# A change to a kernel

A Trainium2 kernel in raw Bass. Each change is traced through the code before it is run; then its result is given, and at the end why.

## The inputs

From the reference program:

~~~python
kernel_name = 'mk_early_fusion_d1_tok_img1024_r4_ef8edb'
~~~

The reference program's inputs, by name, type and shape:

~~~text
x: float32 [8, 3, 96, 96]
txt: float32 [8, 128, 256]
L0_tok_W: float32 [256, 768]
L0_tok_b: float32 [256]
L0_tok_pos_embd: float32 [1, 36, 256]
L0_attn_Wq: float32 [256, 256]
L0_attn_bq: float32 [256]
L0_attn_Wk: float32 [256, 256]
L0_attn_bk: float32 [256]
L0_attn_Wv: float32 [256, 256]
L0_attn_bv: float32 [256]
L0_attn_Wo: float32 [256, 256]
L0_attn_bo: float32 [256]
L0_attn_Wqs: float32 [3, 16]
L0_attn_bqs: float32 [3]
L0_attn_Wks: float32 [3, 16]
L0_attn_bks: float32 [3]
L0_attn_Wvs: float32 [3, 16]
L0_attn_bvs: float32 [3]
L0_attn_temp: float32 []
L0_ffn_Wg: float32 [256, 8]
L0_ffn_bg: float32 [8]
L0_ffn_W1: float32 [8, 256, 1024]
L0_ffn_b1: float32 [8, 1024]
L0_ffn_W2: float32 [8, 1024, 256]
L0_ffn_b2: float32 [8, 256]
~~~

## The kernel

This version passes the check below. Parts that the changes do not touch are left out, as marked.

~~~python
from contextlib import ExitStack
import numpy as np
import concourse.bass as bass
from concourse import mybir
F32 = mybir.dt.float32
F32R = mybir.dt.float32r
I32 = mybir.dt.int32
ACT = mybir.ActivationFunctionType
ALU = mybir.AluOpType
AX = mybir.AxisListType
B, NIMG, NTXT, D, H, HD = 8, 36, 128, 256, 16, 16
PATCH, CH, IMG = 16, 3, 96
PD = CH * PATCH * PATCH
T = NIMG + NTXT
C = T // 2
NBLK = 2 * B
NTOK = B * T
E, HID = 8, 1024
P = 128
SLOTS = 128
TILES = (NTOK - E) // SLOTS + E
G = 4
DC = D // P
KC = PD // P
HC = HID // P
EB = 3
EPS = 1e-5
CONST = {}
SMALL = {}
def _columns(table, *items):
    at = 0
    for name, width in items:
        table[name] = (at, at + width)
        at += width
    return at
CONST_W = _columns(CONST, ("ident", P), ("before", P), ("iota", P), ("sel", G * P), ("restart", P),
                   ("tile_start", 32), ("full", P), ("tokid", NBLK), ("backward", E))
SMALL_W = _columns(SMALL, ("bq", 2), ("bk", 2), ("bv", 2), ("bk_rows", G), ("bqs_rows", 1),
                   ("bks_rows", 1), ("bvs_rows", 1), ("temp", 1), ("b1", E * HC), ("wg", DC * E))
def host_constants():
    c = np.zeros((P, CONST_W), np.float32)
    def put(name, value):
        a, b = CONST[name]
        c[:value.shape[0], a:b] = value.reshape(value.shape[0], b - a)
    put("ident", np.eye(P, dtype=np.float32))
    put("before", np.triu(np.ones((P, P), np.float32), 1))
    put("iota", np.tile(np.arange(P, dtype=np.float32), (P, 1)))
# ... lines 48 to 57 left out
    put("tile_start", np.tile(SLOTS * np.arange(32, dtype=np.float32), (P, 1)))
# ... lines 59 to 61 left out
    put("backward", np.tile(E - np.arange(E, dtype=np.float32), (P, 1)))
    return c
def program(nc, patches, tok_wt, tok_b, pos3, txt, const, small, wq, wk, wv, wk_pad, wv_t, wo_t, wo_pad, mq, ma, mb,
            bo, bg, w1, w2, b2, out):
    x2_dram = nc.dram_tensor("normed_rows", [NTOK + 1, D], F32).ap()
    h2_dram = nc.dram_tensor("residual_rows", [NTOK + 1, D], F32).ap()
    out_rows = out.rearrange("b t d -> (b t) d")
    with ExitStack() as ctx:
        def sb(name, shape, dt=F32, scope=ctx):
            return scope.enter_context(nc.sbuf_tensor(name, shape, dt))
        def sem(name):
            return ctx.enter_context(nc.semaphore(name))
        bank = [ctx.enter_context(nc.psum_tensor(f"bank{i}", [P, 512], F32)) for i in range(8)]
# ... lines 75 to 99 left out
        with ExitStack() as at:
            wqh, wql = (sb(n, [P, DC, 512], F32R, at) for n in ("wqh", "wql"))
            wkh, wkl = (sb(n, [P, DC, 512], F32R, at) for n in ("wkh", "wkl"))
            wch, wcl = (sb(n, [P, DC, 2, P], F32R, at) for n in ("wch", "wcl"))
# ... lines 104 to 106 left out
            qbias = sb("qbias", [P, G], F32, at)
            cbias = sb("cbias", [P, 2], F32, at)
            obias = sb("obias", [C, D], F32, at)
            xhat = sb("xhat", [P, 2, D], F32, at)
            xth, xtl = (sb(n, [P, DC, T], F32R, at) for n in ("xth", "xtl"))
            crossa = sb("crossa", [P, T], F32, at)
            prod = sb("prod", [P, T], F32, at)
            prodh, prodl = (sb(n, [P, T], F32R, at) for n in ("prodh", "prodl"))
            qh, ql = (sb(n, [P, 2, G, T], F32R, at) for n in ("qh", "ql"))
            kh, kl = (sb(n, [P, G, T], F32R, at) for n in ("kh", "kl"))
            kbh, kbl = (sb(n, [P, 2, G, 4, T], F32R, at) for n in ("kbh", "kbl"))
            V = sb("V", [P, 2, 2, H, 32], F32, at)
            mx = sb("mx", [C, 8, 2, 2], F32, at)
            pr = sb("pr", [P, 4, 2, 2, T], F32, at)
            prt = sb("prt", [P, 4, 2, T], F32, at)
            den = sb("den", [P, T], F32, at)
            rden = sb("rden", [P, T], F32, at)
            AO = sb("AO", [P, G, T], F32, at)
# ... lines 125 to 138 left out
        earlier = sb("earlier", [C, E, NBLK])
# ... lines 140 to 162 left out
        Y = sb("Y", [P, D])
        def con(name, rows=P):
            a, b = CONST[name]
            return cst[0:rows, a:b]
        def smal(name):
            a, b = SMALL[name]
            return sml[:, a:b]
        ident = con("ident")
# ... lines 171 to 177 left out
        parts_hi, parts_done = sem("parts_hi"), sem("parts_done")
        xhat_ok = sem("xhat_ok")
        xt_ps, xth_ok, xtl_ok = sem("xt_ps"), sem("xth_ok"), sem("xtl_ok")
        cr_ps, cra_ok, prod_ok, prodh_ok, prods_ok = (sem(n) for n in ("cr_ps", "cra_ok", "prod_ok", "prodh_ok", "prods_ok"))
        q_ps, qh_ok, ql_ok = sem("q_ps"), sem("qh_ok"), sem("ql_ok")
        k_ps, kh_ok, kl_ok = sem("k_ps"), sem("kh_ok"), sem("kl_ok")
        v_ps, v_ok = sem("v_ps"), sem("v_ok")
        kb_ok = [sem("kb_ok0"), sem("kb_ok1")]
        s_ps, mx_ok, sub_ok, exp_ok = sem("s_ps"), sem("mx_ok"), sem("sub_ok"), sem("exp_ok")
        t_ps, prt_ok, pv_ps = sem("t_ps"), sem("prt_ok"), sem("pv_ps")
        den_ok, rden_ok, ao_ok = sem("den_ok"), sem("rden_ok"), sem("ao_ok")
# ... lines 189 to 197 left out
        NW = 11
        PARTS = [(0, 80), (80, C)]
        def first(b):
            return isinstance(b, int) and b == 0
        def few(b):
            return isinstance(b, int) and b < 2
        def kb_count(b, u):
            return 64 * (b - u) + 128
        block = ctx.enter_context(nc.Block())
        @block.sync
        def _(sp):
# ... lines 209 to 234 left out
            def k_blocks(pb, u):
                sp.wait_ge(kh_ok, 2 * pb + 2)
                for j in range(4):
                    sp.dma_start(kbh[32 * j:32 * j + 32, u, :, j, :].bitcast(F32),
                                 kh[32 * j:32 * j + 32, :, :].bitcast(F32)).then_inc(kb_ok[u], 16)
                sp.wait_ge(kl_ok, 2 * pb + 2)
                for j in range(4):
                    sp.dma_start(kbl[32 * j:32 * j + 32, u, :, j, :].bitcast(F32),
                                 kl[32 * j:32 * j + 32, :, :].bitcast(F32)).then_inc(kb_ok[u], 16)
            sp.wait_ge(pads_zero, 1)
            k_blocks(0, 0)
# ... lines 246 to 268 left out
        def _(pe):
# ... lines 270 to 296 left out
            last.then_inc(fold_ps, 1)
            def passes(out_ap, w_hi, w_lo, x_hi, x_lo, more=False):
                terms = [(w, x, d) for w, x in ((w_hi, x_hi), (w_lo, x_hi), (w_hi, x_lo)) for d in range(DC)]
                for n, (w, x, d) in enumerate(terms):
                    last = mm(out_ap, w(d), x(d), start=(n == 0), stop=(not more and n == len(terms) - 1))
                return last
            def turn_x(pb):
                pe.wait_ge(xhat_ok, pb + 1)
                if not first(pb):
                    pe.wait_ge(kl_ok, 2 * pb)
                for c in range(2):
                    for d in range(DC):
                        last = nc.tensor.transpose(bank[6][:, P * (2 * d + c):P * (2 * d + c) + P],
                                                   xhat[:, c, P * d:P * d + P], ident)
                last.then_inc(xt_ps, 1)
            def cross_operands(pb):
                pe.wait_ge(xtl_ok, pb + 1)
                if not first(pb):
                    pe.wait_ge(v_ok, pb)
                for x in range(2):
                    last = passes(bank[7][:, T * x:T * x + T], lambda d: wch[:, d, x, :], lambda d: wcl[:, d, x, :],
                                  lambda d: xth[:, d, :], lambda d: xtl[:, d, :])
                last.then_inc(cr_ps, 1)
            def out_projection(ob):
                pe.wait_ge(ao_ok, G * ob + G)
                for c in range(2):
                    for g in range(G):
                        last = mm(bank[6][0:C, D * c:D * c + D], AO[:, g, C * c:C * c + C], wo_s[:, g, :],
                                  start=(g == 0), stop=(g == G - 1))
                last.then_inc(o_ps, 1)
            def q_groups(pb, half):
                if half == 0:
                    pe.wait_ge(prod_ok, pb + 1)
                elif not few(pb):
                    pe.wait_ge(h_ok, pb - 1)
                for x in range(2):
                    g = 2 * half + x
                    last = passes(bank[7 - half][:, T * x:T * x + T], lambda d: wqh[:, d, P * g:P * g + P],
                                  lambda d: wql[:, d, P * g:P * g + P], lambda d: xth[:, d, :], lambda d: xtl[:, d, :])
                last.then_inc(q_ps, 1)
            def k_groups(pb, half):
                pe.wait_ge(ql_ok, 2 * pb + half + 1)
                if half == 0:
                    pe.wait_ge(prods_ok, pb + 1)
                for x in range(2):
                    g = 2 * half + x
                    o = bank[7 - half][:, T * x:T * x + T]
                    passes(o, lambda d: wkh[:, d, P * g:P * g + P], lambda d: wkl[:, d, P * g:P * g + P],
                           lambda d: xth[:, d, :], lambda d: xtl[:, d, :], more=True)
                    mm(o, sel_r[:, g, :], prodh[:, :], start=False, stop=False)
                    last = mm(o, sel_r[:, g, :], prodl[:, :], start=False, stop=True)
                last.then_inc(k_ps, 1)
            def v_rows(pb):
                pe.wait_ge(kl_ok, 2 * pb + 1)
                for c in range(2):
                    last = passes(bank[7][0:C, D * c:D * c + D], lambda d: xth[:, d, C * c:C * c + C],
                                  lambda d: xtl[:, d, C * c:C * c + C], lambda d: wvh[:, d, :], lambda d: wvl[:, d, :])
                last.then_inc(v_ps, 1)
            def piece(k, pb):
                if k == 0:
                    turn_x(pb)
                elif k == 1:
                    cross_operands(pb)
                elif k == 2:
                    if not few(pb):
                        out_projection(pb - 2)
                elif k in (3, 4):
                    q_groups(pb, k - 3)
                elif k in (5, 6):
                    k_groups(pb, k - 5)
                else:
                    v_rows(pb)
            def scores(b, u, p):
                if p == 0:
                    pe.wait_ge(kb_ok[u], kb_count(b, u))
                g, j = p // 2, 2 * (p % 2)
                for c in range(2):
                    if not (isinstance(b, int) and b == 0 and p == 0):
                        pe.wait_ge(sub_ok, 16 * b + 2 * p + c - 1)
                    for n, (q, kb) in enumerate(((qh, kbh), (ql, kbh), (qh, kbl))):
                        last = mm(bank[c][0:C, 0:2 * T], q[:, u, g, C * c:C * c + C], kb[:, u, g, j:j + 2, :],
                                  start=(n == 0), stop=(n == 2))
                    last.then_inc(s_ps, 1)
            def turn_probs(b, h):
                p = h // 2
                if h % 2 == 0:
                    pe.wait_ge(exp_ok, 8 * b + p + 1)
                if not (isinstance(b, int) and b == 0 and h < 2):
                    pe.wait_ge(prt_ok, 16 * b + h - 1)
                for k in range(2):
                    for c in range(2):
                        at_ = P * (2 * k + c)
                        last = nc.tensor.transpose(bank[2 + h % 2][0:C, at_:at_ + P],
                                                   pr[:, p % 4, c, h % 2, C * k:C * k + C], ident)
                last.then_inc(t_ps, 1)
            def weigh_values(b, u, h):
                g, j = h // 4, h % 4
                if h == 0:
                    pe.wait_ge(v_ok, b + 1)
                if j == 0 and not (isinstance(b, int) and b == 0 and g == 0):
                    pe.wait_ge(ao_ok, G * b + g)
                pe.wait_ge(prt_ok, 16 * b + h + 1)
                for k in range(2):
                    last = mm(bank[4][32 * j:32 * j + 32, 0:T], V[:, u, k, h, :], prt[:, h % 4, k, :],
                              start=(k == 0), stop=(k == 1))
                last.then_inc(pv_ps, 1)
            def batch(b, u, project=True):
                for s in range(11):
                    if s < 8:
                        scores(b, u, s)
                        if project:
                            piece(s, b + 1)
                        elif s == 2:
                            pe.wait_ge(kl_ok, 2 * B)
                            out_projection(b - 1)
                    if 2 <= s < 10:
                        turn_probs(b, 2 * (s - 2))
                        turn_probs(b, 2 * (s - 2) + 1)
                    if s >= 3:
                        weigh_values(b, u, 2 * (s - 3))
                        weigh_values(b, u, 2 * (s - 3) + 1)
            pe.wait_ge(parts_done, 1)
            pe.wait_ge(pads_zero, 1)
            for k in range(8):
# ... lines 421 to 426 left out
            pe.wait_ge(h_ok, B - 1)
            out_projection(B - 1)
            def turn_rows(q):
                pe.wait_ge(x2_ok, 2 * q + 2)
                if q >= 2:
                    pe.wait_ge(g_ok, q - 1)
                for x in range(2):
                    for d in range(DC):
                        n = 2 * x + d
                        last = nc.tensor.transpose(bank[q % 2][:, C * n:C * n + C], X2[:, 2 * q + x, P * d:P * d + P],
                                                   ident[0:C, 0:C])
                last.then_inc(g_ps, 1)
            def gate(q):
                pe.wait_ge(g_ok, q + 1)
                for x in range(2):
                    blk = 2 * q + x
                    for d in range(DC):
                        last = mm(bank[2][0:C, E * blk:E * blk + E], x2t[:, q % 2, 2 * x + d, :],
                                  smal("wg")[:, E * d:E * d + E], start=(d == 0), stop=(d == DC - 1))
                last.then_inc(lg_ps, 1)
# ... lines 447 to 453 left out
            mm(bank[3][0:C, 0:E * NBLK], con("full", C)[:, 0:C], earlier[:, :, :], start=False, stop=True)
            mm(bank[4][:, 0:E], con("full", C), upto[:, :, NBLK - 1], start=True, stop=True).then_inc(rank_ps, 1)
            pe.wait_ge(slots_hot, 1)
            for blk in range(NBLK):
# ... lines 458 to 460 left out
            def turn_tile(t):
                pe.wait_ge(gx_in, 16 * t + 16)
                for d in range(DC):
                    last = nc.tensor.transpose(bank[6][:, P * d:P * d + P], gx[:, P * d:P * d + P], ident)
                last.then_inc(tx_ps, 1)
            def first_product(t, e):
                pe.wait_ge(tx_ok, t + 1)
                for n in range(2):
                    for d in range(DC):
                        last = mm(bank[n][:, :], xt[:, d, :], W1s[:, bass.ds(e, 1), d, 512 * n:512 * n + 512],
                                  start=(d == 0), stop=(d == DC - 1))
                    last.then_inc(l1_ps, 1)
            def turn_hidden(t):
                pe.wait_ge(z_ok, 2 * t + 2)
                for k in range(HC):
                    last = nc.tensor.transpose(bank[2 + k // 4][:, P * (k % 4):P * (k % 4) + P], z[:, P * k:P * k + P], ident)
                    if k % 4 == 3:
                        last.then_inc(zt_ps, 1)
            def second_product(t, e):
                pe.wait_ge(silu_ok, HC * t + HC)
                if not first(t):
                    pe.wait_ge(y1_ok, t)
                for k in range(HC):
                    last = mm(bank[4][:, 0:D], ht[:, k, :], W2s[:, bass.ds(e, 1), k, :], start=(k == 0), stop=(k == HC - 1))
                last.then_inc(l2_ps, 1)
            def expert(t):
                return pe.value_load(et[0:1, bass.ds(t, 1)], min_val=0, max_val=E - 1)
# ... lines 488 to 504 left out
        def _(act):
            fn = nc.scalar.activation
            act.wait_ge(aggr_done, 1)
            fn(sd[:, :], mv[:, :, 1], ACT.Sqrt).then_inc(sd_done, 1)
            def high_x(pb):
                act.wait_ge(xt_ps, pb + 1)
                fn(xth[:, :, :].rearrange("p d (c t) -> p (d c) t", c=2),
                   bank[6][:, :].rearrange("p (n t) -> p n t", t=P)[:, :, 0:C], ACT.Copy).then_inc(xth_ok, 1)
            def cross_a(pb):
                act.wait_ge(cr_ps, pb + 1)
                fn(crossa[:, :], bank[7][:, 0:T], ACT.Identity, bias=cbias[:, 0:1]).then_inc(cra_ok, 1)
            def high_q(pb, u, half):
                act.wait_ge(q_ps, 2 * pb + half + 1)
                for x in range(2):
                    g = 2 * half + x
                    last = fn(qh[:, u, g, :], bank[7 - half][:, T * x:T * x + T], ACT.Identity, bias=qbias[:, g:g + 1])
                last.then_inc(qh_ok, 1)
            def high_k(pb, u, half):
                if half == 0 and not first(pb):
                    act.wait_ge(kb_ok[1 - u], kb_count(pb - 1, 1 - u))
                act.wait_ge(k_ps, 2 * pb + half + 1)
                for x in range(2):
                    g = 2 * half + x
                    last = fn(kh[:, g, :], bank[7 - half][:, T * x:T * x + T], ACT.Identity,
                              bias=smal("bk_rows")[:, g:g + 1])
                last.then_inc(kh_ok, 1)
            def values(pb, u):
                act.wait_ge(v_ps, pb + 1)
                fn(V[0:C, u, :, :, 0:HD], bank[7][0:C, :].rearrange("p (k h f) -> p k h f", k=2, h=H),
                   ACT.Copy).then_inc(v_ok, 1)
            def piece(k, pb, u):
                if k == 0:
                    high_x(pb)
                elif k == 1:
                    cross_a(pb)
                elif k in (3, 4):
                    high_q(pb, u, k - 3)
                elif k in (5, 6):
                    high_k(pb, u, k - 5)
                elif k == 7:
                    values(pb, u)
            def copy_turned(b, h):
                act.wait_ge(t_ps, 16 * b + h + 1)
                if not (isinstance(b, int) and b == 0 and h < 4):
                    act.wait_ge(pv_ps, 16 * b + h - 3)
                fn(prt[0:C, h % 4, :, :].rearrange("p k (c t) -> p (k c) t", c=2),
                   bank[2 + h % 2][0:C, :].rearrange("p (n t) -> p n t", t=P)[:, :, 0:C], ACT.Copy).then_inc(prt_ok, 1)
            def exps(b, p):
                act.wait_ge(sub_ok, 16 * b + 2 * p + 2)
                w = pr[0:C, p % 4, :, :, :]
                fn(w, w, ACT.Exp).then_inc(exp_ok, 1)
            def batch(b, u, project=True):
                for s in range(11):
                    if s < 8 and project:
                        piece(s, b + 1, 1 - u)
                    if 2 <= s < 10:
                        copy_turned(b, 2 * (s - 2))
                        copy_turned(b, 2 * (s - 2) + 1)
                    if s < 8:
                        exps(b, s)
            act.wait_ge(parts_done, 1)
            act.wait_ge(pads_zero, 1)
            for k in range(8):
                piece(k, 0, 0)
# ... lines 569 to 573 left out
            act.wait_ge(aggr_done, 2)
            fn(sd[:, :], mv[:, :, 1], ACT.Sqrt).then_inc(sd_done, 1)
            for q in range(NBLK // 2):
                act.wait_ge(g_ps, q + 1)
                if q >= 2:
                    act.wait_ge(lg_ps, q - 1)
                fn(x2t[:, q % 2, :, :], bank[q % 2][:, 0:4 * C].rearrange("p (n t) -> p n t", t=C),
                   ACT.Copy).then_inc(g_ok, 1)
            act.wait_ge(lgsub_ok, 1)
            fn(ex[:, :, :], ex[:, :, :], ACT.Exp).then_inc(ex_ok, 1)
            def copy_tile(t):
                act.wait_ge(tx_ps, t + 1)
                if not first(t):
                    act.wait_ge(l1_ps, 2 * t)
                fn(xt[:, :, :], bank[6][:, 0:D].rearrange("p (d t) -> p d t", t=P), ACT.Copy).then_inc(tx_ok, 1)
            def silu(t):
                act.wait_ge(b1_ok, t + 1)
                for k in range(HC):
                    if k % 4 == 0:
                        act.wait_ge(zt_ps, 2 * t + k // 4 + 1)
                    fn(ht[:, k, :], bank[2 + k // 4][:, P * (k % 4):P * (k % 4) + P], ACT.Silu,
                       bias=b1c[:, k:k + 1]).then_inc(silu_ok, 1)
            copy_tile(0)
            copy_tile(1)
# ... lines 598 to 603 left out
        def _(dve):
# ... lines 605 to 623 left out
            for d in range(DC):
                v.tensor_scalar(wqh[:, d, :], bank[3 + d][:, :], temp, None, ALU.mult).then_inc(parts_hi, 1)
            v.tensor_copy(wch[:, :, :, :], bank[5][:, :].rearrange("p (d x n) -> p d x n", d=DC, x=2)).then_inc(parts_hi, 1)
            v.tensor_scalar(qbias[:, :], bank[6][:, 0:G], smal("bqs_rows"), temp, ALU.add, ALU.mult)
            v.tensor_tensor(cbias[:, 0:1], bank[6][:, 4:5], smal("bks_rows"), ALU.add)
# ... lines 629 to 635 left out
            v.tensor_tensor(wcl[:, :, :, :], bank[5][:, :].rearrange("p (d x n) -> p d x n", d=DC, x=2),
                            wch[:, :, :, :].bitcast(F32), ALU.subtract).then_inc(parts_done, 1)
            def row_stats(round_):
                for blk in range(NBLK):
# ... lines 640 to 653 left out
            def normed(pb):
                if not first(pb):
                    dve.wait_ge(xt_ps, pb)
                for c in range(2):
                    blk = 2 * pb + c
                    last = v.tensor_scalar(xhat[0:C, c:c + 1, :], Hs[:, bass.ds(blk, 1), :], mv[:, bass.ds(blk, 1), 0],
                                           rstd[:, bass.ds(blk, 1)], ALU.subtract, ALU.mult)
                last.then_inc(xhat_ok, 1)
            def low_x(pb):
                dve.wait_ge(xth_ok, pb + 1)
                v.tensor_tensor(xtl[:, :, :].rearrange("p d (c t) -> p (d c) t", c=2),
                                bank[6][:, :].rearrange("p (n t) -> p n t", t=P)[:, :, 0:C],
                                xth[:, :, :].bitcast(F32).rearrange("p d (c t) -> p (d c) t", c=2),
                                ALU.subtract).then_inc(xtl_ok, 1)
            def cross_products(pb):
                dve.wait_ge(cra_ok, pb + 1)
                v.scalar_tensor_tensor(prod[:, :], bank[7][:, T:2 * T], cbias[:, 1:2], crossa[:, :],
                                       ALU.add, ALU.mult).then_inc(prod_ok, 1)
            def low_q(pb, u, half):
                dve.wait_ge(qh_ok, 2 * pb + half + 1)
                for x in range(2):
                    g = 2 * half + x
                    last = v.scalar_tensor_tensor(ql[:, u, g, :], bank[7 - half][:, T * x:T * x + T], qbias[:, g:g + 1],
                                                  qh[:, u, g, :].bitcast(F32), ALU.add, ALU.subtract)
                last.then_inc(ql_ok, 1)
            def low_k(pb, u, half):
                if half == 0 and not first(pb):
                    dve.wait_ge(kb_ok[1 - u], kb_count(pb - 1, 1 - u))
                dve.wait_ge(kh_ok, 2 * pb + half + 1)
                for x in range(2):
                    g = 2 * half + x
                    last = v.scalar_tensor_tensor(kl[:, g, :], bank[7 - half][:, T * x:T * x + T],
                                                  smal("bk_rows")[:, g:g + 1], kh[:, g, :].bitcast(F32),
                                                  ALU.add, ALU.subtract)
                last.then_inc(kl_ok, 1)
            def add_out(ob):
                dve.wait_ge(hb_ok, ob + 1)
                dve.wait_ge(o_ps, ob + 1)
                rows = Hs[:, bass.ds(2 * ob, 2), :]
                v.tensor_tensor(rows, bank[6][0:C, :].rearrange("p (c d) -> p c d", c=2), rows, ALU.add).then_inc(h_ok, 1)
            def piece(k, pb, u):
                if k == 0:
                    low_x(pb)
                elif k == 1:
                    cross_products(pb)
                elif k == 2:
                    if not few(pb):
                        add_out(pb - 2)
                elif k in (3, 4):
                    low_q(pb, u, k - 3)
                elif k in (5, 6):
                    low_k(pb, u, k - 5)
            def shift(b, p):
                for c in range(2):
                    n = 2 * p + c
                    sc = bank[c][0:C, 0:2 * T].rearrange("p (h t) -> p h t", h=2)
                    dve.wait_ge(s_ps, 16 * b + n + 1)
                    v.tensor_reduce(mx[:, p, c, :], sc, AX.X, ALU.max).then_inc(mx_ok, 1)
                    if c == 0 and not (isinstance(b, int) and b == 0 and p < 4):
                        dve.wait_ge(t_ps, 16 * b + 2 * p - 6)
                    dve.wait_ge(mx_ok, 16 * b + n + 1)
                    v.tensor_tensor(pr[0:C, p % 4, c, :, :], sc, mx[:, p, c, :].unsqueeze(2).to_broadcast([C, 2, T]),
                                    ALU.subtract).then_inc(sub_ok, 1)
            def normalise(b, g):
                dve.wait_ge(parts_done, 1)
                dve.wait_ge(pv_ps, 16 * b + 4 * g + 4)
                v.stream_shuffle(den[:, :], bank[4][:, 0:T], [16 + (i % 16) for i in range(32)]).then_inc(den_ok, 1)
                dve.wait_ge(den_ok, G * b + g + 1)
                v.reciprocal(rden[:, :], den[:, :]).then_inc(rden_ok, 1)
                if g == 0 and not first(b):
                    dve.wait_ge(o_ps, b)
                dve.wait_ge(rden_ok, G * b + g + 1)
                v.tensor_tensor(AO[:, g, :], bank[4][:, 0:T], rden[:, :], ALU.mult).then_inc(ao_ok, 1)
            def batch(b, u, project=True, norm_next=True):
                for s in range(11):
                    if s < 8 and project:
                        piece(s, b + 1, 1 - u)
                    if s == 2 and not project:
                        add_out(b - 1)
                    if s < 8:
                        shift(b, s)
                    if s == 6 and project and norm_next:
                        normed(b + 2)
                    if s >= 4 and s % 2 == 0:
                        normalise(b, (s - 4) // 2)
# ... lines 739 to 751 left out
            add_out(B - 1)
            count = [0]
            def link(ins):
                count[0] += 1
                ins.then_inc(dve_step, 1)
                dve.wait_ge(dve_step, count[0])
            dve.wait_ge(h_ok, B)
            row_stats(2)
            for blk in range(NBLK):
                v.tensor_scalar(X2[:, blk, :], Hs[:, blk, :], mv[:, blk, 0:1], rstd[:, blk:blk + 1],
                                ALU.subtract, ALU.mult).then_inc(x2_ok, 1)
            dve.wait_ge(ld_b2, 32)
            dve.wait_ge(lg_ps, NBLK // 2)
# ... lines 765 to 767 left out
            wide = lgmax[:, :].unsqueeze(2).to_broadcast([C, NBLK, E])
            v.tensor_tensor(ex[:, :, :], lg[:, :, :], wide, ALU.subtract).then_inc(lgsub_ok, 1)
            link(v.tensor_tensor(hit[:, :, :], lg[:, :, :], wide, ALU.is_equal))
            link(v.tensor_tensor(hit[:, :, :], hit[:, :, :], con("backward", C).unsqueeze(1).to_broadcast([C, NBLK, E]), ALU.mult))
# ... lines 772 to 774 left out
            link(v.tensor_tensor_scan(upto[:, :, :].rearrange("p e b -> p (e b)"), con("restart", C),
                                      onehot[:, :, :].rearrange("p e b -> p (e b)"), 0.0, ALU.mult, ALU.add))
            v.tensor_tensor(earlier[:, :, :], upto[:, :, :], onehot[:, :, :], ALU.subtract).then_inc(hot_ok, 1)
            dve.wait_ge(ex_ok, 1)
            link(v.tensor_reduce(exsum[:, :], ex[:, :, :], AX.X, ALU.add))
# ... lines 780 to 802 left out
            v.tensor_tensor(tile_hot[:, :, 0, :], tile_hot[:, :, 0, :],
                            con("tokid", C).unsqueeze(2).to_broadcast([C, NBLK, TILES]), ALU.mult).then_inc(slots_hot, 1)
            link(v.tensor_tensor(et_cmp[:, :, :], tiles_upto[0:1, :].unsqueeze(1).to_broadcast([1, TILES, E]),
                                 con("iota", 1)[:, 0:TILES].unsqueeze(2).to_broadcast([1, TILES, E]), ALU.is_le))
# ... lines 807 to 811 left out
            def expert(t):
                return dve.value_load(et[0:1, bass.ds(t, 1)], min_val=0, max_val=E - 1)
            def tile_bias(t, e):
                if not first(t):
                    dve.wait_ge(silu_ok, HC * t)
                v.tensor_copy(b1c[:, :].unsqueeze(1), smal("b1").rearrange("p (e k) -> p e k", e=E)[:, bass.ds(e, 1), :]).then_inc(b1_ok, 1)
            def copy_hidden(t):
                if not first(t):
                    dve.wait_ge(zt_ps, 2 * t)
                for n in range(2):
                    dve.wait_ge(l1_ps, 2 * t + n + 1)
                    v.tensor_copy(z[:, 512 * n:512 * n + 512], bank[n][:, :]).then_inc(z_ok, 1)
            def finish(t, e):
                dve.wait_ge(l2_ps, t + 1)
                if not first(t):
                    dve.wait_ge(y_ok, t)
                v.tensor_tensor(y1[:, :].unsqueeze(1), bank[4][:, 0:D].unsqueeze(1), b2_s[:, bass.ds(e, 1), :], ALU.add).then_inc(y1_ok, 1)
                dve.wait_ge(gh_in, 16 * t + 16)
                if not first(t):
                    dve.wait_ge(sc_out, 16 * t)
                dve.wait_ge(y1_ok, t + 1)
                v.scalar_tensor_tensor(Y[:, :], y1[:, :], wslot[:, bass.ds(t, 1)], gh[:, :], ALU.mult, ALU.add).then_inc(y_ok, 1)
# ... lines 834 to 853 left out
            def parts_of_products(pb):
                pool.wait_ge(prod_ok, pb + 1)
                g.tensor_tensor(prodh[:, :], prod[:, :], con("full")[:, 0:1].to_broadcast([P, T]), ALU.mult).then_inc(prodh_ok, 1)
                pool.wait_ge(prodh_ok, pb + 1)
                g.tensor_tensor(prodl[:, :], prod[:, :], prodh[:, :].bitcast(F32), ALU.subtract).then_inc(prods_ok, 1)
            def add_out_bias(b):
                rows = Hs[:, bass.ds(2 * b, 2), :]
                g.tensor_tensor(rows, rows, obias[:, :].unsqueeze(1).to_broadcast([C, 2, D]), ALU.add).then_inc(hb_ok, 1)
# ... lines 862 to 871 left out
            def gather_normed(t):
                g.indirect_dma_start(out=gx[:, :], out_offset=None, in_=x2_dram,
                                     in_offset=bass.IndirectOffsetOnAxis(ap=ids[:, t:t + 1], axis=0)).then_inc(gx_in, 16)
            def gather_residual(t):
                g.indirect_dma_start(out=gh[:, :], out_offset=None, in_=h2_dram,
                                     in_offset=bass.IndirectOffsetOnAxis(ap=ids[:, t:t + 1], axis=0)).then_inc(gh_in, 16)
            def scatter(t):
                pool.wait_ge(y_ok, t + 1)
                g.indirect_dma_start(out=out_rows, out_offset=bass.IndirectOffsetOnAxis(ap=ids[:, t:t + 1], axis=0),
                                     in_=Y[:, :], in_offset=None, bounds_check=NTOK - 1, oob_is_err=False).then_inc(sc_out, 16)
# ... lines 882 to 893 left out
def kernel(x, txt, L0_tok_W, L0_tok_b, L0_tok_pos_embd, L0_attn_Wq, L0_attn_bq, L0_attn_Wk, L0_attn_bk, L0_attn_Wv,
# ... lines 895 to 948 left out
    args = {k: nc.dram_tensor(f"in_{k}", a.shape, mybir.dt.from_np(a.dtype), kind="ExternalInput").ap()
            for k, a in arrays.items()}
    out = nc.dram_tensor("out_0", (B, T, D), F32, kind="ExternalOutput").ap()
# ... lines 952 to 955 left out
~~~

## The check

Each version is built for the chip and then run in the instruction-level simulator with its race detector on. The run must end, and the outputs must be finite and agree with the reference within bounds. A version can fail by a data race, a semaphore race, a deadlock, NaN or inf, wrong values, a read of memory that it has not written, or a refusal by the build. The simulator fills memory that was never written with NaN and refuses most reads of bytes that still belong to an earlier tile.

## Change 1, to the kernel above

~~~diff
--- before.py
+++ after.py
@@ -71,7 +71,10 @@
             return scope.enter_context(nc.sbuf_tensor(name, shape, dt))
         def sem(name):
             return ctx.enter_context(nc.semaphore(name))
-        bank = [ctx.enter_context(nc.psum_tensor(f"bank{i}", [P, 512], F32)) for i in range(8)]
+        pair01 = ctx.enter_context(nc.psum_tensor("bank01", [P, 2, 512], F32))
+        pair23 = ctx.enter_context(nc.psum_tensor("bank23", [P, 2, 512], F32))
+        bank = [pair01[:, 0, :], pair01[:, 1, :], pair23[:, 0, :], pair23[:, 1, :]]
+        bank += [ctx.enter_context(nc.psum_tensor(f"bank{i}", [P, 512], F32)) for i in range(4, 8)]
         Hs = sb("Hs", [C, NBLK, D])
         cst = sb("cst", [P, CONST_W])
         sml = sb("sml", [P, SMALL_W])
@@ -201,6 +204,10 @@
             return isinstance(b, int) and b == 0
         def few(b):
             return isinstance(b, int) and b < 2
+        def piece_bank(pb, piece_):
+            alone = {"x": 0, "cross": 1, "q0": 2, "q1": 3, "k0": 4, "k1": 5, "v": 6}
+            shared = {"x": 6, "cross": 7, "q0": 7, "q1": 6, "k0": 7, "k1": 6, "v": 7}
+            return bank[(alone if first(pb) else shared)[piece_]]
         def kb_count(b, u):
             return 64 * (b - u) + 128
         block = ctx.enter_context(nc.Block())
@@ -302,11 +309,11 @@
                 return last
             def turn_x(pb):
                 pe.wait_ge(xhat_ok, pb + 1)
-                if not first(pb):
+                if not few(pb):
                     pe.wait_ge(kl_ok, 2 * pb)
                 for c in range(2):
                     for d in range(DC):
-                        last = nc.tensor.transpose(bank[6][:, P * (2 * d + c):P * (2 * d + c) + P],
+                        last = nc.tensor.transpose(piece_bank(pb, "x")[:, P * (2 * d + c):P * (2 * d + c) + P],
                                                    xhat[:, c, P * d:P * d + P], ident)
                 last.then_inc(xt_ps, 1)
             def cross_operands(pb):
@@ -314,7 +321,7 @@
                 if not first(pb):
                     pe.wait_ge(v_ok, pb)
                 for x in range(2):
-                    last = passes(bank[7][:, T * x:T * x + T], lambda d: wch[:, d, x, :], lambda d: wcl[:, d, x, :],
+                    last = passes(piece_bank(pb, "cross")[:, T * x:T * x + T], lambda d: wch[:, d, x, :], lambda d: wcl[:, d, x, :],
                                   lambda d: xth[:, d, :], lambda d: xtl[:, d, :])
                 last.then_inc(cr_ps, 1)
             def out_projection(ob):
@@ -325,31 +332,33 @@
                                   start=(g == 0), stop=(g == G - 1))
                 last.then_inc(o_ps, 1)
             def q_groups(pb, half):
-                if half == 0:
+                if half == 0 and not first(pb):
                     pe.wait_ge(prod_ok, pb + 1)
-                elif not few(pb):
+                elif half == 1 and not few(pb):
                     pe.wait_ge(h_ok, pb - 1)
                 for x in range(2):
                     g = 2 * half + x
-                    last = passes(bank[7 - half][:, T * x:T * x + T], lambda d: wqh[:, d, P * g:P * g + P],
+                    last = passes(piece_bank(pb, f"q{half}")[:, T * x:T * x + T], lambda d: wqh[:, d, P * g:P * g + P],
                                   lambda d: wql[:, d, P * g:P * g + P], lambda d: xth[:, d, :], lambda d: xtl[:, d, :])
                 last.then_inc(q_ps, 1)
             def k_groups(pb, half):
-                pe.wait_ge(ql_ok, 2 * pb + half + 1)
+                if not first(pb):
+                    pe.wait_ge(ql_ok, 2 * pb + half + 1)
                 if half == 0:
                     pe.wait_ge(prods_ok, pb + 1)
                 for x in range(2):
                     g = 2 * half + x
-                    o = bank[7 - half][:, T * x:T * x + T]
+                    o = piece_bank(pb, f"k{half}")[:, T * x:T * x + T]
                     passes(o, lambda d: wkh[:, d, P * g:P * g + P], lambda d: wkl[:, d, P * g:P * g + P],
                            lambda d: xth[:, d, :], lambda d: xtl[:, d, :], more=True)
                     mm(o, sel_r[:, g, :], prodh[:, :], start=False, stop=False)
                     last = mm(o, sel_r[:, g, :], prodl[:, :], start=False, stop=True)
                 last.then_inc(k_ps, 1)
             def v_rows(pb):
-                pe.wait_ge(kl_ok, 2 * pb + 1)
+                if not first(pb):
+                    pe.wait_ge(kl_ok, 2 * pb + 1)
                 for c in range(2):
-                    last = passes(bank[7][0:C, D * c:D * c + D], lambda d: xth[:, d, C * c:C * c + C],
+                    last = passes(piece_bank(pb, "v")[0:C, D * c:D * c + D], lambda d: xth[:, d, C * c:C * c + C],
                                   lambda d: xtl[:, d, C * c:C * c + C], lambda d: wvh[:, d, :], lambda d: wvl[:, d, :])
                 last.then_inc(v_ps, 1)
             def piece(k, pb):
@@ -358,10 +367,12 @@
                 elif k == 1:
                     cross_operands(pb)
                 elif k == 2:
+                    q_groups(pb, 0)
+                elif k == 3:
                     if not few(pb):
                         out_projection(pb - 2)
-                elif k in (3, 4):
-                    q_groups(pb, k - 3)
+                elif k == 4:
+                    q_groups(pb, 1)
                 elif k in (5, 6):
                     k_groups(pb, k - 5)
                 else:
@@ -369,52 +380,51 @@
             def scores(b, u, p):
                 if p == 0:
                     pe.wait_ge(kb_ok[u], kb_count(b, u))
+                if not (isinstance(b, int) and b == 0 and p == 0):
+                    pe.wait_ge(sub_ok, 8 * b + p)
                 g, j = p // 2, 2 * (p % 2)
                 for c in range(2):
-                    if not (isinstance(b, int) and b == 0 and p == 0):
-                        pe.wait_ge(sub_ok, 16 * b + 2 * p + c - 1)
                     for n, (q, kb) in enumerate(((qh, kbh), (ql, kbh), (qh, kbl))):
                         last = mm(bank[c][0:C, 0:2 * T], q[:, u, g, C * c:C * c + C], kb[:, u, g, j:j + 2, :],
                                   start=(n == 0), stop=(n == 2))
-                    last.then_inc(s_ps, 1)
-            def turn_probs(b, h):
-                p = h // 2
-                if h % 2 == 0:
-                    pe.wait_ge(exp_ok, 8 * b + p + 1)
-                if not (isinstance(b, int) and b == 0 and h < 2):
-                    pe.wait_ge(prt_ok, 16 * b + h - 1)
-                for k in range(2):
-                    for c in range(2):
-                        at_ = P * (2 * k + c)
-                        last = nc.tensor.transpose(bank[2 + h % 2][0:C, at_:at_ + P],
-                                                   pr[:, p % 4, c, h % 2, C * k:C * k + C], ident)
+                last.then_inc(s_ps, 1)
+            def turn_probs(b, p):
+                pe.wait_ge(exp_ok, 8 * b + p + 1)
+                if not (isinstance(b, int) and b == 0 and p == 0):
+                    pe.wait_ge(prt_ok, 8 * b + p)
+                for x in range(2):
+                    for k in range(2):
+                        for c in range(2):
+                            at_ = P * (2 * k + c)
+                            last = nc.tensor.transpose(bank[2 + x][0:C, at_:at_ + P],
+                                                       pr[:, p % 4, c, x, C * k:C * k + C], ident)
                 last.then_inc(t_ps, 1)
-            def weigh_values(b, u, h):
-                g, j = h // 4, h % 4
-                if h == 0:
+            def weigh_values(b, u, p):
+                g = p // 2
+                if p == 0:
                     pe.wait_ge(v_ok, b + 1)
-                if j == 0 and not (isinstance(b, int) and b == 0 and g == 0):
+                if p % 2 == 0 and not (isinstance(b, int) and b == 0 and g == 0):
                     pe.wait_ge(ao_ok, G * b + g)
-                pe.wait_ge(prt_ok, 16 * b + h + 1)
-                for k in range(2):
-                    last = mm(bank[4][32 * j:32 * j + 32, 0:T], V[:, u, k, h, :], prt[:, h % 4, k, :],
-                              start=(k == 0), stop=(k == 1))
+                pe.wait_ge(prt_ok, 8 * b + p + 1)
+                for h in (2 * p, 2 * p + 1):
+                    j = h % 4
+                    for k in range(2):
+                        last = mm(bank[4][32 * j:32 * j + 32, 0:T], V[:, u, k, h, :], prt[:, h % 4, k, :],
+                                  start=(k == 0), stop=(k == 1))
                 last.then_inc(pv_ps, 1)
             def batch(b, u, project=True):
-                for s in range(11):
-                    if s < 8:
-                        scores(b, u, s)
-                        if project:
-                            piece(s, b + 1)
-                        elif s == 2:
-                            pe.wait_ge(kl_ok, 2 * B)
-                            out_projection(b - 1)
-                    if 2 <= s < 10:
-                        turn_probs(b, 2 * (s - 2))
-                        turn_probs(b, 2 * (s - 2) + 1)
-                    if s >= 3:
-                        weigh_values(b, u, 2 * (s - 3))
-                        weigh_values(b, u, 2 * (s - 3) + 1)
+                for s in range(8):
+                    scores(b, u, s)
+                    tb, tu, tp = (b, u, s - 2) if s >= 2 else (b - 1, 1 - u, s + 6)
+                    if s >= 2 or not first(b):
+                        turn_probs(tb, tp)
+                    if project:
+                        piece(s, b + 1)
+                    elif s == 3:
+                        pe.wait_ge(kl_ok, 2 * B)
+                        out_projection(b - 1)
+                    if s >= 2 or not first(b):
+                        weigh_values(tb, tu, tp)
             pe.wait_ge(parts_done, 1)
             pe.wait_ge(pads_zero, 1)
             for k in range(8):
@@ -424,6 +434,9 @@
                 batch(2 * i + 1, 1)
                 batch(2 * i + 2, 0)
             batch(B - 1, 1, project=False)
+            for p in (6, 7):
+                turn_probs(B - 1, p)
+                weigh_values(B - 1, 1, p)
             pe.wait_ge(h_ok, B - 1)
             out_projection(B - 1)
             def turn_rows(q):
@@ -509,15 +522,15 @@
             def high_x(pb):
                 act.wait_ge(xt_ps, pb + 1)
                 fn(xth[:, :, :].rearrange("p d (c t) -> p (d c) t", c=2),
-                   bank[6][:, :].rearrange("p (n t) -> p n t", t=P)[:, :, 0:C], ACT.Copy).then_inc(xth_ok, 1)
+                   piece_bank(pb, "x")[:, :].rearrange("p (n t) -> p n t", t=P)[:, :, 0:C], ACT.Copy).then_inc(xth_ok, 1)
             def cross_a(pb):
                 act.wait_ge(cr_ps, pb + 1)
-                fn(crossa[:, :], bank[7][:, 0:T], ACT.Identity, bias=cbias[:, 0:1]).then_inc(cra_ok, 1)
+                fn(crossa[:, :], piece_bank(pb, "cross")[:, 0:T], ACT.Identity, bias=cbias[:, 0:1]).then_inc(cra_ok, 1)
             def high_q(pb, u, half):
                 act.wait_ge(q_ps, 2 * pb + half + 1)
                 for x in range(2):
                     g = 2 * half + x
-                    last = fn(qh[:, u, g, :], bank[7 - half][:, T * x:T * x + T], ACT.Identity, bias=qbias[:, g:g + 1])
+                    last = fn(qh[:, u, g, :], piece_bank(pb, f"q{half}")[:, T * x:T * x + T], ACT.Identity, bias=qbias[:, g:g + 1])
                 last.then_inc(qh_ok, 1)
             def high_k(pb, u, half):
                 if half == 0 and not first(pb):
@@ -525,43 +538,44 @@
                 act.wait_ge(k_ps, 2 * pb + half + 1)
                 for x in range(2):
                     g = 2 * half + x
-                    last = fn(kh[:, g, :], bank[7 - half][:, T * x:T * x + T], ACT.Identity,
+                    last = fn(kh[:, g, :], piece_bank(pb, f"k{half}")[:, T * x:T * x + T], ACT.Identity,
                               bias=smal("bk_rows")[:, g:g + 1])
                 last.then_inc(kh_ok, 1)
             def values(pb, u):
                 act.wait_ge(v_ps, pb + 1)
-                fn(V[0:C, u, :, :, 0:HD], bank[7][0:C, :].rearrange("p (k h f) -> p k h f", k=2, h=H),
+                fn(V[0:C, u, :, :, 0:HD], piece_bank(pb, "v")[0:C, :].rearrange("p (k h f) -> p k h f", k=2, h=H),
                    ACT.Copy).then_inc(v_ok, 1)
             def piece(k, pb, u):
                 if k == 0:
                     high_x(pb)
                 elif k == 1:
                     cross_a(pb)
-                elif k in (3, 4):
-                    high_q(pb, u, k - 3)
+                elif k in (2, 4):
+                    high_q(pb, u, k // 2 - 1)
                 elif k in (5, 6):
                     high_k(pb, u, k - 5)
                 elif k == 7:
                     values(pb, u)
-            def copy_turned(b, h):
-                act.wait_ge(t_ps, 16 * b + h + 1)
-                if not (isinstance(b, int) and b == 0 and h < 4):
-                    act.wait_ge(pv_ps, 16 * b + h - 3)
-                fn(prt[0:C, h % 4, :, :].rearrange("p k (c t) -> p (k c) t", c=2),
-                   bank[2 + h % 2][0:C, :].rearrange("p (n t) -> p n t", t=P)[:, :, 0:C], ACT.Copy).then_inc(prt_ok, 1)
+            def copy_turned(b, p):
+                act.wait_ge(t_ps, 8 * b + p + 1)
+                if not (isinstance(b, int) and b == 0 and p < 2):
+                    act.wait_ge(pv_ps, 8 * b + p - 1)
+                r = 2 * (p % 2)
+                fn(prt[0:C, r:r + 2, :, :].rearrange("p h k (c t) -> p h (k c) t", c=2),
+                   pair23[0:C, :, :].rearrange("p h (n t) -> p h n t", t=P)[:, :, :, 0:C], ACT.Copy).then_inc(prt_ok, 1)
             def exps(b, p):
-                act.wait_ge(sub_ok, 16 * b + 2 * p + 2)
+                act.wait_ge(sub_ok, 8 * b + p + 1)
                 w = pr[0:C, p % 4, :, :, :]
                 fn(w, w, ACT.Exp).then_inc(exp_ok, 1)
             def batch(b, u, project=True):
-                for s in range(11):
-                    if s < 8 and project:
+                for s in range(8):
+                    if s >= 2:
+                        copy_turned(b, s - 2)
+                    elif not first(b):
+                        copy_turned(b - 1, s + 6)
+                    exps(b, s)
+                    if project:
                         piece(s, b + 1, 1 - u)
-                    if 2 <= s < 10:
-                        copy_turned(b, 2 * (s - 2))
-                        copy_turned(b, 2 * (s - 2) + 1)
-                    if s < 8:
-                        exps(b, s)
             act.wait_ge(parts_done, 1)
             act.wait_ge(pads_zero, 1)
             for k in range(8):
@@ -571,6 +585,8 @@
                 batch(2 * i + 1, 1)
                 batch(2 * i + 2, 0)
             batch(B - 1, 1, project=False)
+            for p in (6, 7):
+                copy_turned(B - 1, p)
             act.wait_ge(aggr_done, 2)
             fn(sd[:, :], mv[:, :, 1], ACT.Sqrt).then_inc(sd_done, 1)
             for q in range(NBLK // 2):
@@ -662,18 +678,18 @@
             def low_x(pb):
                 dve.wait_ge(xth_ok, pb + 1)
                 v.tensor_tensor(xtl[:, :, :].rearrange("p d (c t) -> p (d c) t", c=2),
-                                bank[6][:, :].rearrange("p (n t) -> p n t", t=P)[:, :, 0:C],
+                                piece_bank(pb, "x")[:, :].rearrange("p (n t) -> p n t", t=P)[:, :, 0:C],
                                 xth[:, :, :].bitcast(F32).rearrange("p d (c t) -> p (d c) t", c=2),
                                 ALU.subtract).then_inc(xtl_ok, 1)
             def cross_products(pb):
                 dve.wait_ge(cra_ok, pb + 1)
-                v.scalar_tensor_tensor(prod[:, :], bank[7][:, T:2 * T], cbias[:, 1:2], crossa[:, :],
+                v.scalar_tensor_tensor(prod[:, :], piece_bank(pb, "cross")[:, T:2 * T], cbias[:, 1:2], crossa[:, :],
                                        ALU.add, ALU.mult).then_inc(prod_ok, 1)
             def low_q(pb, u, half):
                 dve.wait_ge(qh_ok, 2 * pb + half + 1)
                 for x in range(2):
                     g = 2 * half + x
-                    last = v.scalar_tensor_tensor(ql[:, u, g, :], bank[7 - half][:, T * x:T * x + T], qbias[:, g:g + 1],
+                    last = v.scalar_tensor_tensor(ql[:, u, g, :], piece_bank(pb, f"q{half}")[:, T * x:T * x + T], qbias[:, g:g + 1],
                                                   qh[:, u, g, :].bitcast(F32), ALU.add, ALU.subtract)
                 last.then_inc(ql_ok, 1)
             def low_k(pb, u, half):
@@ -682,7 +698,7 @@
                 dve.wait_ge(kh_ok, 2 * pb + half + 1)
                 for x in range(2):
                     g = 2 * half + x
-                    last = v.scalar_tensor_tensor(kl[:, g, :], bank[7 - half][:, T * x:T * x + T],
+                    last = v.scalar_tensor_tensor(kl[:, g, :], piece_bank(pb, f"k{half}")[:, T * x:T * x + T],
                                                   smal("bk_rows")[:, g:g + 1], kh[:, g, :].bitcast(F32),
                                                   ALU.add, ALU.subtract)
                 last.then_inc(kl_ok, 1)
@@ -696,28 +712,26 @@
                     low_x(pb)
                 elif k == 1:
                     cross_products(pb)
-                elif k == 2:
+                elif k == 3:
                     if not few(pb):
                         add_out(pb - 2)
-                elif k in (3, 4):
-                    low_q(pb, u, k - 3)
+                elif k in (2, 4):
+                    low_q(pb, u, k // 2 - 1)
                 elif k in (5, 6):
                     low_k(pb, u, k - 5)
+            def find_max(b, p):
+                dve.wait_ge(s_ps, 8 * b + p + 1)
+                v.tensor_reduce(mx[:, p, :, :], scored, AX.X, ALU.max).then_inc(mx_ok, 1)
             def shift(b, p):
-                for c in range(2):
-                    n = 2 * p + c
-                    sc = bank[c][0:C, 0:2 * T].rearrange("p (h t) -> p h t", h=2)
-                    dve.wait_ge(s_ps, 16 * b + n + 1)
-                    v.tensor_reduce(mx[:, p, c, :], sc, AX.X, ALU.max).then_inc(mx_ok, 1)
-                    if c == 0 and not (isinstance(b, int) and b == 0 and p < 4):
-                        dve.wait_ge(t_ps, 16 * b + 2 * p - 6)
-                    dve.wait_ge(mx_ok, 16 * b + n + 1)
-                    v.tensor_tensor(pr[0:C, p % 4, c, :, :], sc, mx[:, p, c, :].unsqueeze(2).to_broadcast([C, 2, T]),
-                                    ALU.subtract).then_inc(sub_ok, 1)
+                if not (isinstance(b, int) and b == 0 and p < 4):
+                    dve.wait_ge(t_ps, 8 * b + p - 3)
+                dve.wait_ge(mx_ok, 8 * b + p + 1)
+                v.tensor_tensor(pr[0:C, p % 4, :, :, :], scored, mx[:, p, :, :].unsqueeze(3).to_broadcast([C, 2, 2, T]),
+                                ALU.subtract).then_inc(sub_ok, 1)
+            scored = pair01[0:C, :, 0:2 * T].rearrange("p c (h t) -> p c h t", h=2)
+            def take_sums():
+                v.stream_shuffle(den[:, :], bank[4][:, 0:T], [16 + (i % 16) for i in range(32)]).then_inc(den_ok, 1)
             def normalise(b, g):
-                dve.wait_ge(parts_done, 1)
-                dve.wait_ge(pv_ps, 16 * b + 4 * g + 4)
-                v.stream_shuffle(den[:, :], bank[4][:, 0:T], [16 + (i % 16) for i in range(32)]).then_inc(den_ok, 1)
                 dve.wait_ge(den_ok, G * b + g + 1)
                 v.reciprocal(rden[:, :], den[:, :]).then_inc(rden_ok, 1)
                 if g == 0 and not first(b):
@@ -725,17 +739,20 @@
                 dve.wait_ge(rden_ok, G * b + g + 1)
                 v.tensor_tensor(AO[:, g, :], bank[4][:, 0:T], rden[:, :], ALU.mult).then_inc(ao_ok, 1)
             def batch(b, u, project=True, norm_next=True):
-                for s in range(11):
-                    if s < 8 and project:
-                        piece(s, b + 1, 1 - u)
-                    if s == 2 and not project:
-                        add_out(b - 1)
-                    if s < 8:
-                        shift(b, s)
+                for s in range(8):
+                    find_max(b, s)
+                    complete = s in (4, 6) or (s in (0, 2) and not first(b))
+                    if complete:
+                        take_sums()
+                    shift(b, s)
+                    if complete:
+                        normalise(*((b, s // 2 - 2) if s >= 4 else (b - 1, s // 2 + 2)))
                     if s == 6 and project and norm_next:
                         normed(b + 2)
-                    if s >= 4 and s % 2 == 0:
-                        normalise(b, (s - 4) // 2)
+                    if project:
+                        piece(s, b + 1, 1 - u)
+                    elif s == 3:
+                        add_out(b - 1)
             dve.wait_ge(pads_zero, 1)
             normed(0)
             for k in range(8):
@@ -749,6 +766,10 @@
             batch(B - 3, 1)
             batch(B - 2, 0, norm_next=False)
             batch(B - 1, 1, project=False)
+            for g in (2, 3):
+                dve.wait_ge(pv_ps, 8 * (B - 1) + 2 * g + 2)
+                take_sums()
+                normalise(B - 1, g)
             add_out(B - 1)
             count = [0]
             def link(ins):
~~~

### Trace

1. The hunks, in order.
 - PSUM: banks 0/1 and 2/3 become two tensors, `pair01` and `pair23`, with slices as `bank[0..3]`.
 - `piece_bank`: projection pieces of pb 0 use banks 0 to 6 (x 0, cross 1, q0 2, q1 3, k0 4, k1 5, v 6); later pb use 6/7 as before.
 - `turn_x`: the `kl_ok` wait now starts at pb 2 (`not few`). `q_groups`, `k_groups`, `v_rows`: their waits on `prod_ok`, `ql_ok`, `kl_ok` are skipped for pb 0.
 - PE `piece`: q0 moves to k=2, the out projection to k=3.
 - `scores`, `turn_probs`, `weigh_values` go by head pair, eight increments per batch on `s_ps`, `t_ps`, `pv_ps`; the last two pairs of a batch move into the next batch, with a tail for B-1.
 - ACT: one copy over banks 2 and 3; `exps` waits on `8*b+p+1`; same deferral.
 - DVE: `find_max`, `shift`, `take_sums`, `normalise`; the waits on `parts_done` and `pv_ps` leave `normalise`.

2. New operands. `scored` is `pair01[0:C, :, 0:2*T]`, viewed as C × 2 × 2 × 164: a partition dim and three free dims. 328 columns lie inside each 512-column bank. `mx[:, p, :, :].unsqueeze(3)` broadcasts to the same shape. The ACT copy reads 2 × 4 × 82 and writes `prt[0:C, r:r+2, ...]`, where (k c) merges because k steps 164 = 2·82. The Trainium skill states that one instruction may read several PSUM banks. Each matmul still writes one bank. `scored` is assigned in the function body before `batch` calls `find_max`. Legal.

3. Scores counts. Pair p of batch b raises `s_ps` to 8b+p+1, which `find_max` awaits; `mx_ok` and `sub_ok` follow at the same value. Before pair p+1, PE waits `sub_ok` ≥ 8b+p+1, so both bank reads are finished before banks 0 and 1 are overwritten. For b=1, p=0 it waits for 8, the end of batch 0. Agrees.

4. Does slot reuse in `pr` and `prt` hold? `pr[p % 4]` at p=4 needs turn 0 done: `t_ps` ≥ 8b+1, and 8·b+4-3 = 8b+1. For b=1, p=0 the wait is 5, meaning pair 4 of batch 0, which held slot 0. `prt` slots r, r+1 at p=2 wait `pv_ps` ≥ 8b+1, pair 0. Banks 2/3 are protected by `prt_ok` ≥ 8b+p before turn p. All close.

5. Does `take_sums` lack its `pv_ps` wait? At s=4 DVE has waited `s_ps` ≥ 8b+5. PE issued `weigh_values` for pairs 0 and 1 at s=2 and 3, before `scores(b,u,4)`. The skill says matmuls start and complete in program order, so the scores increment proves both pairs landed. At s=6 pairs 2,3; at s=0 pairs 4,5 of b-1; at s=2 pairs 6,7. Groups are 0, 1, 2, 3 accordingly. Next writes to bank 4 wait `ao_ok` ≥ 4b+g, so they cannot overtake the reads. The tail has explicit waits on 8(B-1)+6 and +8. The `parts_done` wait is covered since PE passed `parts_done` before any score. Closed.

6. Is there a cycle? PE at s=3 projects batch b-1 after `ao_ok` ≥ 4b, which DVE gives at s=2 from pairs weighed at s=0 and s=1. DVE at s=4 needs `o_ps` ≥ b, given at PE s=3. `q_groups` half 1 at s=4 needs `h_ok` ≥ pb-1, given by DVE s=3. q0 at s=2 needs `prod_ok`, from DVE s=1. No wait points forward.

7. Prologue banks. Bank 0: `scores(0)` writes it; the reads by `high_x(0)` and `low_x(0)` precede `xtl_ok` 1, which PE awaited in `cross_operands(0)`. Bank 1: `k_groups(0,0)` waited `prods_ok` 1, which follows `prod_ok`, which follows `cra_ok`. Banks 2 to 5: `scores(0,0,0)` waits `kb_ok[0]` ≥ 128, which the DMAs reach only after `kh_ok` 2 and `kl_ok` 2; ACT and DVE are strict FIFO, so q0, q1, k0 and k1 reads precede these. `ql` and `qh` are complete by the same path.

8. Bank 6 remains. For pb 0, `v_rows(0)` writes `piece_bank(0, "v")` = bank 6 and raises `v_ps` to 1; ACT `values(0, 0)` waits `v_ps` ≥ 1, reads bank 6 and raises `v_ok` to 1. Who writes bank 6 next? `batch(0,0)` at s=0 issues `scores(0,0,0)`, no turn, then `piece(0, 1)` = `turn_x(1)`, whose bank is shared x = 6.

9. What orders that transpose after the `values(0)` read? `turn_x(1)` waits `xhat_ok` ≥ 2 only, since `few(1)` is true. `xhat_ok` 2 is raised by DVE's `normed(1)`, which waits `xt_ps` ≥ 1; none of the DVE pieces waits on `v_ok`. `scores(0,0,0)` waited `kb_ok[0]` ≥ 128: that comes from `kh_ok` 2 and `kl_ok` 2. On ACT, `kh_ok` 2 is raised by `high_k(0,1)` at k=6, before `values` at k=7. It says nothing of `values`. The first `pe.wait_ge(v_ok, pb)` is in `cross_operands(1)`, at s=1, after the transpose; `weigh_values` waits `v_ok` later still.

10. Could the left-out PE lines 421 to 426 hold a wait? The later hunk shows 424 to 426 as batch calls; 421 to 423 must hold the prologue piece, the first batch and the loop header. In the old layout v sat in bank 7, where the wait in `cross_operands` guarded it, and x followed k1 in bank 6 under `kl_ok`. Even restoring the `kl_ok` 2 wait at pb 1 would not name the `values` read. The suspicion stands: an ACT read of bank 6 and a PE write of bank 6, unordered.

11. How likely in time? The kb DMAs take about two microseconds, so the ACT copy normally ends first and values would likely come out right. A detector that works on ordering still sees the pair. By the skill, a real overlap in one bank × quadrant is a collision.

12. Rest: uses of banks 0 to 2 before `parts_done` are left out and not judged. The `qh` and `V` halves for b+1 are the halves of b-1, whose scores and weighing are finished by s=1, before q0 at s=2. Forecast: a data race on bank 6 between `values(0)` and `turn_x(1)`, met at the start of batch 0; no other fault ranks above it.

Verdict before the run: it fails with a data race (chance of passing: 10 in 100).

### Result

The version failed with a data race.

~~~text
PsumBankConflict: PSUM bank conflict (core 0): PE WRITE(bank6) and the earlier Activation READ(bank6) both use PSUM bank 6, partitions 0-31, and nothing orders them: the earlier instruction is Activation instruction #12 and engine PE is only synchronized with Activation instructions through #11.
Prior Instruction I-1983 : ACT Activation wait:S[v_ps]>=1 out=[dt.float32@V_set:[[2048, 82], [32, 32], [1, 16]]] in=[dt.float32@bank6_set:[[512, 82], [1, 512]], 0, 1, 0] func=ActivationFunctionType.Copy  update:S[v_ok]++1
Current Instruction I-332 :  PE Matmult wait:S[xhat_ok]>=2 out=[dt.float32@bank6_set:[[512, 128], [1, 128]]] in=[dt.float32@cst_set:[[1208, 128], [1, 128]], dt.float32@xhat_set:[[512, 128], [1, 128]]] start_tensor_calc=True stop_tensor_calc=True is_transpose=True tile_size=(128, 128) tile_position=(0, 0) 
~~~

## Trying a fix

Steps 8 and 9 found it: PE's I-332 is the `turn_x(1)` transpose, and Activation's I-1983 is the `values(0)` read of bank 6. PE is ordered only through Activation #11, while the read is #12. The repair makes `turn_x(1)` wait for `v_ok` 1.

~~~diff
--- before.py
+++ after.py
@@ -312,4 +312,6 @@
                 if not few(pb):
                     pe.wait_ge(kl_ok, 2 * pb)
+                elif not first(pb):
+                    pe.wait_ge(v_ok, pb)
                 for c in range(2):
                     for d in range(DC):
~~~

`values(0)` raises `v_ok` to 1 when its bank 6 read completes, so the transpose now follows it. That read needs only `v_ps` 1, already issued by PE, so no cycle forms. From pb 2 on, v uses bank 7 and `kl_ok` still guards bank 6; the `v_ok` wait in `cross_operands` guards bank 7. The remaining risk is a second fault hidden behind this early stop, in the deferred pairs or the left-out lines, though the printed counts agree. Chance of passing: 90 in 100.

The patched version passed the check.

The pass confirms, in the simulator, that the `v_ok` wait orders the two bank 6 accesses; the patched version was not run on a chip. The patch cures the fault. It gives up the overlap of the pb 1 transpose with the `values(0)` copy. Hoisting the wait from `cross_operands` ahead of `turn_x` would also serve, but would hold later transposes too. The other hunks were not tested alone.

## Why change 1 failed

The deciding rule, from the message and the Trainium skill's page on PSUM, is that two engines' accesses to one bank and quadrant must be ordered. Before the change v sat in bank 7, where the wait in `cross_operands` covered its copy. The change put v of pb 0 in bank 6, which `turn_x(1)` writes before PE reaches that wait. On a chip an overlap would raise `PSUM_COLLISION` and can return wrong data; the missing order is real, though whether timing makes them overlap is not run.

The trace in hindsight. The forecast was right, and steps 8 and 9 decided it. Step 10 rested in part on left-out PE lines; the result settles that no hidden wait there orders the pair. Step 11's estimate that the copy "normally ends first" is a guess that no run settles. The pass of the patched version supports, in the simulator, the closings of steps 2 to 7. Step 12 left the earlier use of the low banks unjudged; no conflict there was reported in the patched version.

To carry over. When a change moves uses to other PSUM banks or drops waits, find the next writer of each bank, in the following trip too, and the wait, direct or through other engines, that orders it after the reads on every engine that reads the bank.
